# A change to a kernel

A Trainium2 kernel in raw Bass. Each change is traced through the code before it is run; then its result is given, and at the end why.

## The inputs

From the reference program:

~~~python
kernel_name = 'mk_flamingo_gated_d1_seqx_r8_79acd5'
~~~

The reference program's inputs, by name, type and shape:

~~~text
x: float32 [2, 512, 128]
ctx_1024: float32 [2, 154, 128]
g_xattn: float32 [1]
g_ffn: float32 [1]
L0_xattn_Wq: float32 [128, 128]
L0_xattn_Wk: float32 [128, 128]
L0_xattn_Wv: float32 [128, 128]
L0_xattn_Wo: float32 [128, 128]
L0_ffn_Wr: float32 [128, 8]
L0_ffn_W1: float32 [8, 128, 512]
L0_ffn_b1: float32 [8, 512]
L0_ffn_W2: float32 [8, 512, 128]
L0_ffn_b2: float32 [8, 128]
~~~

## The kernel

This version passes the check below. Parts that the changes do not touch are left out, as marked.

~~~python
from contextlib import ExitStack
import concourse.bass as bass
from concourse import mybir
F32 = mybir.dt.float32
F32R = mybir.dt.float32r
BF16 = mybir.dt.bfloat16
F16 = mybir.dt.float16
U32 = mybir.dt.uint32
ALU = mybir.AluOpType
ACT = mybir.ActivationFunctionType
AX = mybir.AxisListType
P = 128
B, S, D = 2, 512, 128
C = 154
H, HD = 16, 8
T = B * S
NT = T // P
QT = S // P
C1 = C - P
CP = P + 32
Q1 = S - P
E, F = 8, 512
FC = F // P
TOPK = 2
CAP = max(1, int(T * 1.25 / E))
SLOTS = TOPK * CAP
# ... lines 27 to 33 left out
OW = HD + 1
NG = 4 * B
VW = 32
SPLIT_FIRST = 6
PRODUCTS = ((0, 0), (0, 1), (1, 0))
PARTS = 3
# ... lines 40 to 43 left out
def build(nc, x, ctxT, gx, gf, wqT, wkT, wvT, woT, wr, w1, b1T, w2, b2, out):
    with ExitStack() as stack:
# ... lines 46 to 49 left out
        def sem(name):
            return stack.enter_context(nc.semaphore(name))
# ... lines 52 to 54 left out
        CT = sb("CT", [P, B, P + 4 * 32])
        WQ, WK, WV, WO = (sb(n, [P, D]) for n in ("WQ", "WK", "WV", "WO"))
        WR = sb("WR", [P, E])
        W1 = sb("W1", [P, 2, F])
        B1 = sb("B1", [P, E, FC])
        W2 = sb("W2", [P, 2, FC, D])
        B2 = sb("B2", [P, E, D])
        G = sb("G", [P, 2])
# ... lines 63 to 67 left out
        block_mask = sb("block_mask", [P, 4])
# ... lines 69 to 74 left out
        fold = sb("fold", [P, 4, OW])
        upto = sb("upto", [P, P], BF16)
        ones = sb("ones", [P, P], BF16)
# ... lines 78 to 94 left out
        q_pack = q_pack_all[:, :].rearrange("p (i b q) -> p i b q", i=4, b=B)
        pack_k = q_pack_all[:, 0:2 * 4 * P].rearrange("p (w i j s d) -> p w i j s d", w=2, i=4, j=4, s=4)
        w1_all = sb("w1_all", [P, E * 2 * F], F32R)
        k_pack = w1_all[:, SPLIT_FIRST * 2 * F:SPLIT_FIRST * 2 * F + 4 * B * CP].rearrange(
            "p (i b k) -> p i b k", i=4, b=B)
        k1 = shared[:, B * H * C:B * H * C + B * 4 * P].rearrange("p (b i j k) -> p b i j k", b=B, i=4, j=4)
        vs = sb("vs", [P, 2 * B, H, PARTS, HD], BF16)
        v0 = sb("v0", [P, B, H, VW], BF16)
        v1 = sb("v1", [P, B, 4, 4, VW], BF16)
        top = sb("top", [P, B, QT, H])
        top2 = sb("top2", [P, QT, H, 4 * HD], BF16)
        p0_all = sb("p0_all", [P, 2 * 4 * S])
        p0 = p0_all[:, :].rearrange("p (t j q) -> p t j q", t=2, j=4)
        p1 = sb("p1", [P, 2, Q1])
# ... lines 109 to 112 left out
        p1_part = sb("p1_part", [P, 2, 2, Q1], F16)
        oT = sb("oT", [P, 2, S])
        v_rest = oT[:, :, :].rearrange("p w (b d) -> p w b d", b=2 * B)
        inv = sb("inv", [P, NG, QT, 4])
        attn = sb("attn", [P, QT, 4, 4, HD])
        attnT = CT[:, :, :].rearrange("p b k -> p (b k)")
        gate = sb("gate", [P, 2])
# ... lines 120 to 139 left out
        w1_part = w1_all[:, :].rearrange("p (e w f) -> p e w f", e=E, w=2)
        w2_low = sb("w2_low", [P, SPLIT_FIRST, 2, FC, D], F32R)
        w2_high = q_pack_all[:, 0:(E - SPLIT_FIRST) * 2 * FC * D].rearrange(
            "p (e w c d) -> p e w c d", e=E - SPLIT_FIRST, w=2, c=FC)
        def w2_part(e):
            return w2_low[:, e] if e < SPLIT_FIRST else w2_high[:, e - SPLIT_FIRST]
        y = p1[:, :, :].rearrange("p t (n d) -> p t n d", d=D)
# ... lines 147 to 151 left out
        av = psum("av", [P, 512])
        turn = [psum(f"turn{n}", [P, 512]) for n in range(2)]
        x_in = [sem(f"x_in{b}") for b in range(B)]
        ctx_in, ctx_rep, wk_in, wv_in, wq_in, wo_in, small_in = (
            sem(n) for n in ("ctx_in", "ctx_rep", "wk_in", "wv_in", "wq_in", "wo_in", "small_in"))
        w_in = [sem(f"w_in{e}") for e in range(E)]
        pool_step = sem("pool_step")
        zero_ready = sem("zero_ready")
        consts1, consts2, consts3 = sem("consts1"), sem("consts2"), sem("consts3")
        laid = sem("laid")
        vec_step = sem("vec_step")
        var_ready, rstd_ready, xn_ready = sem("var_ready"), sem("rstd_ready"), sem("xn_ready")
        kv_ps, kT_ready, v_copied, v_ready = (sem(n) for n in ("kv_ps", "kT_ready", "v_copied", "v_ready"))
        minus_ready, k_packed_ps, k_packed = sem("minus_ready"), sem("k_packed_ps"), sem("k_packed")
        q_packed_ps, q_packed = sem("q_packed_ps"), sem("q_packed")
        kT_split, kTr_first, kTr_ready, k_ready = sem("kT_split"), sem("kTr_first"), sem("kTr_ready"), sem("k_ready")
        xnT_ps, xnT_ready, q_ps, q_high, q_ready = (
            sem(n) for n in ("xnT_ps", "xnT_ready", "q_ps", "q_high", "q_ready"))
# ... lines 170 to 178 stand in the diff
        onehot_ready, slot_ready = sem("onehot_ready"), sem("slot_ready")
        diff_ready, ediff_ready = sem("diff_ready"), sem("ediff_ready")
        sent = sem("sent")
        xs_in = [sem(f"xs_in{e}") for e in range(E)]
        xsT_ps, xsT_ready = sem("xsT_ps"), sem("xsT_ready")
        h_ps, h_ready, h_split = sem("h_ps"), sem("h_ready"), sem("h_split")
        y_ps, y_ready = sem("y_ps"), sem("y_ready")
        back = sem("back")
        yk_in = [sem(f"yk_in{n}") for n in range(4)]
        fin_ready, stored = sem("fin_ready"), sem("stored")
        x_d = x.rearrange("(n p) d -> p n d", p=P)
        out_d = out.rearrange("(n p) d -> p n d", p=P)
        res_d = results.rearrange("(k n p) d -> p k n d", p=P, k=TOPK)
        POST = 5
        NPIECES = 4
        BESIDE = [(6, 0, 1), (7, 0, 3)]
        BEHIND = [(5, 0, 0), (6, 0, 2), (7, 0, 4)]
# ... lines 196 to 214 stand in the diff
            sp.dma_start(X[:, 0:QT, :], x_d[:, 0:QT, :]).then_inc(x_in[0], 16)
            sp.dma_start(CT[:, :, 0:C], ctxT[:, :, 0:C]).then_inc(ctx_in, 16)
            sp.dma_start(CT[:, :, C:CP], ctxT[:, :, 0:CP - C]).then_inc(ctx_in, 16)
            sp.dma_start(X[:, QT:NT, :], x_d[:, QT:NT, :]).then_inc(x_in[1], 16)
            sp.dma_start(WV[:, :], wvT).then_inc(wv_in, 16)
            sp.wait_ge(zero_ready, 1)
            sp.dma_start(slots.rearrange("(p n) r -> p n r", p=P),
                         slot0[:, :].unsqueeze(1).to_broadcast([P, E * SLOTS // P, ROW])).then_inc(laid, 16)
            sp.dma_start(results.rearrange("(p n) d -> p n d", p=P),
                         zeros[:, :].unsqueeze(1).to_broadcast([P, TOPK * T // P, D])).then_inc(laid, 16)
            sp.dma_start(G[:, 0:1], gx.partition_broadcast(P)).then_inc(small_in, 16)
            sp.dma_start(G[:, 1:2], gf.partition_broadcast(P)).then_inc(small_in, 16)
            sp.dma_start(WR[:, :], wr).then_inc(small_in, 16)
            sp.dma_start(B1[:, :, :], b1T).then_inc(small_in, 16)
            sp.dma_start(WO[:, :], woT).then_inc(wo_in, 16)
            sp.dma_start(B2[:, :, :], b2.partition_broadcast(P)).then_inc(wo_in, 16)
            for e in range(E):
                if e >= 2:
                    sp.wait_ge(w_split, e - 1)
                sp.dma_start(W1[:, e % 2, :], w1[e]).then_inc(w_in[e], 16)
                sp.dma_start(W2[:, e % 2, :, :], w2[e].rearrange("(c p) d -> p c d", p=P)).then_inc(w_in[e], 16)
# ... lines 236 to 252 left out
        def _(pool):
            steps = [0]
            def step(ins):
                steps[0] += 1
                ins.then_inc(pool_step, 1)
                pool.wait_ge(pool_step, steps[0])
            pool.memset(zeros[:, :], 0.0)
            step(pool.memset(slot0[:, :], 0.0))
            step(pool.memset(slot0[:, D:D + 1], FAR))
# ... lines 262 to 275 left out
            def packing(dst, part_of):
                for pair, part in enumerate(part_of):
                    m = dst[:, part, :, :, pair, :]
                    last = pool.affine_select(out=m, in_=m, compare_op=ALU.not_equal, fill=1.0, base=0,
                                              pattern=[[-HD, 4], [-32, 4], [-1, HD]], channel_multiplier=1)
                return last
            def root(b, n):
                pool.wait_ge(var_ready, n)
                nc.gpsimd.tensor_tensor(rstd[:, QT * b:QT * b + QT], mean_var[:, QT * b:QT * b + QT, 1],
                                        half[:, 0:QT], ALU.pow).then_inc(rstd_ready, 1)
# ... lines 286 to 290 left out
            for b in range(B):
                pool.tensor_copy(CT[:, b, CP:P + 4 * 32].rearrange("p (j k) -> p j k", k=32),
                                 CT[:, b, P:CP].unsqueeze(1).to_broadcast([P, 3, 32])).then_inc(ctx_rep, 1)
            root(0, 1)
            pool.wait_ge(cleared, 1)
            packing(pack_raw[:, 0], [kp for kp, qp in PRODUCTS]).then_inc(pack_raw_ready, 1)
            packing(pack_raw[:, 1], [qp for kp, qp in PRODUCTS]).then_inc(pack_raw_ready, 1)
            root(1, 2)
            pool.wait_ge(cleared, 2)
            step(pool.memset(v0[:, :, :, PARTS * HD:PARTS * HD + 1], 1.0))
            for j in range(4):
                step(pool.memset(v1[32 * j:32 * j + C1, :, :, j, PARTS * HD:PARTS * HD + 1], 1.0))
            step(pool.memset(block_mask[:, :], 1.0))
            step(pool.affine_select(out=block_mask[:, :], in_=block_mask[:, :], compare_op=ALU.is_ge,
                                    fill=0.0, base=0, pattern=[[-32, 4]], channel_multiplier=1))
            step(pool.affine_select(out=block_mask[:, :], in_=block_mask[:, :], compare_op=ALU.is_ge,
                                    fill=0.0, base=31, pattern=[[32, 4]], channel_multiplier=-1))
            def keys_for_max(b, h0):
                pool.tensor_tensor(kTr[:, b, h0:H],
                                   kT_part[:, 0, b, 0:C].unsqueeze(1).to_broadcast([P, H - h0, C]),
                                   head_mask[:, :, :].rearrange("p i j -> p (i j)")[:, h0:H].unsqueeze(2)
                                   .to_broadcast([P, H - h0, C]), ALU.mult).then_inc(kTr_ready, 1)
            pool.wait_ge(kT_split, 1)
            keys_for_max(0, FIRST_HEADS)
            pool.memset(mask_k1[:, :], 0.0)
            step(pool.memset(mask_k0[:, :], 0.0))
            pool.affine_select(out=mask_k0[:, :], in_=mask_k0[:, :], compare_op=ALU.is_ge, fill=NEG,
                               base=0, pattern=[[1, P]], channel_multiplier=-1)
            for j in range(4):
# ... lines 320 to 344 stand in the diff
                      allow_small_or_imprecise_dtypes=True)
            pool.iota(base[:, :, :], pattern=[[CAP, TOPK], [SLOTS, E]], base=-1, channel_multiplier=0,
                      allow_small_or_imprecise_dtypes=True)
            pool.memset(rows[:, :, D:ROW], 0.0)
            pool.memset(choice_row[:, 0:1], 0.0)
            step(pool.memset(choice_row[:, 1:ST], float(T)))
            step(pool.memset(choice_row[0:CAP - P, 1:2], 0.0))
            pool.iota(rows[:, :, D], pattern=[[P, NT]], base=0, channel_multiplier=1,
                      allow_small_or_imprecise_dtypes=True).then_inc(consts3, 1)
            def split_weights(e):
                pool.wait_ge(w_high, e + 1)
# ... lines 356 to 367 stand in the diff
                        out=slots, out_offset=bass.IndirectOffsetOnAxis(ap=slot_of[:, c:c + 1], axis=0),
                        in_=rows[:, c // TOPK, :], in_offset=None,
                        bounds_check=E * SLOTS - 1, oob_is_err=False).then_inc(sent, 16)
            for e in range(SPLIT_FIRST, E):
                split_weights(e)
            for e in range(E):
                pool.wait_ge(y_ready, e + 1)
# ... lines 375 to 383 left out
        def _(act):
            act.dma_start(WK[:, :], wkT).then_inc(wk_in, 16)
            act.dma_start(WQ[:, :], wqT).then_inc(wq_in, 16)
            act.wait_ge(kv_ps, 1)
            act.activation(kT[:, :, :], sc1[:, 0:B * CP], ACT.Copy).then_inc(kT_ready, 1)
            def turned_rows(b):
                act.wait_ge(xnT_ps, b + 1)
                act.activation(xnT[:, b, :], sc[:, b, :], ACT.Copy).then_inc(xnT_ready, 1)
            def high_queries(b):
                act.wait_ge(q_ps, b + 1)
                act.activation(qT[:, 0, b, :], sc[:, 2 + b, :], ACT.Copy).then_inc(q_high, 1)
            def packing(n):
                act.wait_ge(pack_raw_ready, n + 1)
                act.activation((pack_k, pack_q)[n][:, :, :, :, :, :], pack_raw[:, n], ACT.Copy).then_inc(pack_ready, 1)
            turned_rows(0)
            packing(0)
            high_queries(0)
            act.wait_ge(minus_ready, 1)
            for i in range(4):
# ... lines 403 to 434 stand in the diff
                    act.activation(v0[:, b, :, 0:PARTS * HD], vs[:, b].rearrange("p h s d -> p h (s d)"),
                                   ACT.Copy).then_inc(v_ready, 1)
                for b in range(B):
                    last_keys = vs[:, B + b].rearrange("p (j i) s d -> p i j (s d)", i=4)
                    for j in range(4):
# ... lines 440 to 454 stand in the diff
                    act.wait_ge(sc_full, 3 * g + pair + 1)
                    act.activation(p0[:, t, heads, :], sc[:, heads, :], ACT.Exp, scale=SCALE)
                    act.activation(p0_part[:, t, 0, heads, :], sc[:, heads, :], ACT.Exp,
                                   scale=SCALE).then_inc(sc_free, 1)
# ... lines 459 to 468 stand in the diff
                    high_weights(2 * g - 2)
                    high_weights(2 * g - 1)
            copy_values(NG - 1)
            act.wait_ge(sc_full, 3 * NG)
            for e in range(SPLIT_FIRST, E):
                high_weights(e)
            for b in range(B):
# ... lines 476 to 486 left out
        def _(pe):
            uses, full = [0], [0]
            occupied = [None, None]
            def bank(reader=None):
# ... lines 491 to 498 left out
                return turn[n]
            pe.wait_ge(ctx_in, 32)
            pe.wait_ge(wk_in, 16)
            pe.matmul(sc1[:, 0:B * CP], WK[:, :], CT[:, :, 0:CP], start=True, stop=True).then_inc(kv_ps, 1)
# ... lines 503 to 505 left out
            def turn_rows(b):
                pe.wait_ge(xn_ready, b + 1)
                for t in range(QT):
                    mm = pe.transpose(sc[:, b, t * P:t * P + P], xn[:, QT * b + t, :], identf[:, :])
                mm.then_inc(xnT_ps, 1)
# ... lines 511 to 516 left out
            for i in range(4):
                if i >= 2:
                    pe.wait_ge(k_packed, i - 1)
                for part in range(2):
                    mm = pe.matmul((sc1, av)[i % 2][:, 0:B * CP],
                                   pack_k[:, part, i].rearrange("p j s d -> p (j s d)"),
                                   kT_part[:, part].rearrange("p b k -> p (b k)"), start=(part == 0),
                                   stop=(part == 1))
                mm.then_inc(k_packed_ps, 1)
            def maxima(b, todo):
                for qt, h0, nh, keys in todo:
                    ps = bank()
                    o = ps[:, 0:nh * keys].rearrange("p (h k) -> p h k", h=nh)
                    mm = pe.matmul(o, qT[:, 0, b, qt * P:qt * P + P], kTr[:, b, h0:h0 + nh, 0:keys],
                                   start=True, stop=(qt >= 2), skip_group_check=True)
                    if qt == 0:
                        mm = pe.matmul(o, identb[:, :], mask_q[:, 0:nh, :], start=False, stop=True,
                                       skip_group_check=True)
                    if qt == 1:
                        mm = pe.matmul(o[:, :, P:C], identb[:, :], mask_q[:, 0:nh, 0:C1], start=False,
                                       stop=True, skip_group_check=True)
                    mm.then_inc(turn_full, 1)
            use_of = {}
            def pack_dims(b, i, ps):
                for part in range(2):
                    pe.matmul(ps, pack_q[:, part, i].rearrange("p j s d -> p (j s d)"), qT[:, part, b, :],
                              start=(part == 0), stop=False, skip_group_check=True)
            def pack_maxima(i, ps):
                for t in range(QT):
                    mm = pe.matmul(ps[:, t * P:t * P + P],
# ... lines 547 to 565 stand in the diff
                          start=True, stop=False, skip_group_check=True)
                pe.matmul(sc1[:, 0:32], identb[:, :], mask_k1[:, :], start=False, stop=True,
                          skip_group_check=True).then_inc(sc_full, 1)
            def values(g):
                b, i = divmod(g, 4)
                if g:
                    pe.wait_ge(oT_ready, g)
                for part in range(2):
# ... lines 574 to 584 stand in the diff
                                   skip_group_check=True)
# ... lines 586 to 591 stand in the diff
                    mm = pe.matmul(ps[:, t * w:t * w + w], oT[:, g % 2, t * P:t * P + P],
                                   fold[:, :, :].rearrange("p j d -> p (j d)"), start=(t == 0), stop=True,
                                   skip_group_check=True)
                mm.then_inc(turn_full, 1)
                use_of["fold", g] = full[0]
            def post(b, n):
                if n == 0:
                    pe.wait_ge(turn_free, use_of["fold", 4 * b + 3])
                    ps = bank()
                    for t in range(QT):
                        mm = pe.transpose(ps[:, t * P:t * P + P],
                                          attn[:, t].rearrange("p i j d -> p (i j d)"), identf[:, :])
                if n == 1:
# ... lines 605 to 607 left out
                    for t in range(QT):
                        mm = pe.matmul(ps[:, t * D:t * D + D], attnT[:, t * P:t * P + P], WO[:, :],
                                       start=(t == 0), stop=True, skip_group_check=True)
                if n == 2:
                    pe.wait_ge(rows_ready, b + 1)
                    ps = bank()
                    for t in range(QT):
                        mm = pe.transpose(ps[:, t * P:t * P + P], rows[:, QT * b + t, 0:D], identf[:, :])
                if n == 3:
                    pe.wait_ge(turn_free, use_of[2, b])
                    pe.wait_ge(small_in, 64)
                    ps = bank()
                    for t in range(QT):
                        mm = pe.matmul(ps[:, t * E:t * E + E], rowsT[:, t * P:t * P + P], WR[:, :],
                                       start=(t == 0), stop=True, skip_group_check=True)
                if n == 4:
                    pe.wait_ge(onehot_ready, b + 1)
                    pe.wait_ge(consts3, 2)
                    ps = bank()
                    w = TOPK * E
                    for t in range(QT):
                        at = QT * b + t
                        for s in range(at + 1):
                            mm = pe.matmul(ps[:, t * w:t * w + w], ones[:, :] if s < at else upto[:, :],
                                           onehot[:, s].rearrange("p k e -> p (k e)"),
                                           start=(t == 0 and s == 0), stop=(s == at), skip_group_check=True)
                mm.then_inc(turn_full, 1)
                use_of[n, b] = full[0]
            def pack(g):
                b, i = divmod(g, 4)
                ps = bank((q_packed, g + 1))
# ... lines 639 to 687 stand in the diff
            for n in range(POST):
                post(1, n)
            def gather(e):
                ps = turn[e % 2]
                pe.wait_ge(xs_in[e], 32)
                if e == 0:
                    pe.wait_ge(turn_free, full[0])
                if e > 1:
                    pe.wait_ge(xsT_ready, e - 1)
                for n in range(ST):
                    m = P if n < ST - 1 else LAST
                    mm = pe.transpose(ps[:, n * P:n * P + m], xs[0:m, e, n, 0:D], identf[0:m, 0:m])
                mm.then_inc(xsT_ps, 1)
            def up(e):
                pe.wait_ge(w_split, e + 1)
                pe.wait_ge(xsT_ready, e + 1)
                if e == 0:
                    pe.wait_ge(sc_free, 3 * NG)
                for c in range(FC):
                    if e:
                        pe.wait_ge(h_ready, FC * (e - 1) + c + 1)
                    for wp, xp in PRODUCTS:
                        mm = pe.matmul(sc[:, c, 0:SLOTS], w1_part[:, e, wp, c * P:c * P + P],
                                       xsT[:, e % 2, xp, :], start=(wp == xp == 0), stop=(wp == 1))
                    mm.then_inc(h_ps, 1)
            def down(e):
                ps = (sc1, av)[e % 2]
# ... lines 715 to 717 left out
                for n in range(ST):
                    for c in range(FC):
                        for hp, wp in PRODUCTS:
                            mm = pe.matmul(ps[:, n * D:n * D + D], hT_part[:, e % 2, hp, c, n * P:n * P + P],
                                           w2_part(e)[:, wp, c, :], start=(n == 0 and c == 0 and hp == wp == 0),
                                           stop=(c == FC - 1 and hp == 1), skip_group_check=True)
                mm.then_inc(y_ps, 1)
# ... lines 725 to 733 left out
        def _(dve):
            steps, uses, banks, norms = [0], [0], [0], [0]
            def step(ins):
                steps[0] += 1
                ins.then_inc(vec_step, 1)
                dve.wait_ge(vec_step, steps[0])
            def bank():
                uses[0] += 1
                dve.wait_ge(turn_full, uses[0])
                banks[0] += 1
                return turn[(banks[0] - 1) % 2]
            def pass_bank():
                banks[0] += 1
            def layernorm(b, src, dst, ready):
# ... lines 748 to 758 left out
                for t in tiles:
                    last = dve.tensor_scalar(dst[:, t, 0:D], src[:, t, :], mean_var[:, t, 0:1],
                                             rstd[:, t:t + 1], ALU.subtract, ALU.mult)
                last.then_inc(ready, 1)
            def maxima(b, todo):
                for qt, h0, nh, keys in todo:
                    ps = bank()
                    dve.tensor_reduce(top[:, b, qt, h0:h0 + nh],
                                      ps[:, 0:nh * keys].rearrange("p (h k) -> p h k", h=nh),
                                      AX.X, ALU.max).then_inc(turn_free, 1)
            def split_maxima(g):
                b, i = divmod(g, 4)
                dve.wait_ge(turn_free, uses[0])
                heads = slice(4 * i, 4 * i + 4)
                step(dve.tensor_copy(top2[:, :, heads, 3 * HD], top[:, b, :, heads]))
                dve.tensor_tensor(top2[:, :, heads, 3 * HD + 1], top[:, b, :, heads],
                                  top2[:, :, heads, 3 * HD], ALU.subtract).then_inc(top_ready, 1)
            def low_parts(g):
                t = g % 2
                dve.wait_ge(sc_free, 3 * g + 2)
# ... lines 779 to 786 stand in the diff
                dve.tensor_tensor(attn[:, :, g % 4], ps[:, :, :, 0:HD],
                                  inv[:, g].unsqueeze(3).to_broadcast([P, QT, 4, HD]),
                                  ALU.mult).then_inc(turn_free, 1)
            def copy_turned(dst):
                ps = bank()
                dve.tensor_copy(dst, ps[:, 0:S]).then_inc(turn_free, 1)
            def residual(b):
                tiles = slice(QT * b, QT * b + QT)
                ps = bank()
                dve.wait_ge(gate_ready, 1)
                dve.scalar_tensor_tensor(x1[:, tiles, :].rearrange("p t d -> p (t d)"), ps[:, :], gate[:, 0:1],
                                         X[:, tiles, :].rearrange("p t d -> p (t d)"),
                                         ALU.mult, ALU.add).then_inc(turn_free, 1)
                dve.wait_ge(turn_free, uses[0])
                layernorm(b, x1, rows, rows_ready)
            def choose(b):
# ... lines 803 to 813 left out
                dve.wait_ge(consts3, 2)
                oh = onehot[:, QT * b:QT * b + QT].rearrange("p t k e -> p (t k) e")
                dve.tensor_tensor(oh, expert_no[:, :].unsqueeze(1).to_broadcast([P, QT * TOPK, E]),
                                  chosen[:, :, :].rearrange("p t k -> p (t k)").unsqueeze(2)
                                  .to_broadcast([P, QT * TOPK, E]), ALU.is_equal).then_inc(onehot_ready, 1)
                dve.tensor_tensor(diff[:, QT * b:QT * b + QT], best[:, :, 1], best[:, :, 0],
                                  ALU.subtract).then_inc(diff_ready, 1)
                dve.wait_ge(onehot_ready, b + 1)
                oh4 = oh.rearrange("p (t k) e -> p t (k e)", k=TOPK)
                step(dve.tensor_tensor(picked[:, :, :].rearrange("p (t k) e -> p t (k e)", k=TOPK), oh4,
                                       base[:, :, :].rearrange("p k e -> p (k e)").unsqueeze(1)
                                       .to_broadcast([P, QT, TOPK * E]), ALU.mult))
                step(dve.tensor_reduce(first[:, :], picked[:, :, :], AX.X, ALU.add))
            def place(b):
                ps = bank()
                oh = onehot[:, QT * b:QT * b + QT].rearrange("p t k e -> p (t k) e")
                dve.tensor_tensor(picked[:, :, :], ps[:, 0:QT * TOPK * E].rearrange("p (c e) -> p c e", e=E),
                                  oh, ALU.mult).then_inc(turn_free, 1)
                dve.wait_ge(turn_free, uses[0])
                step(dve.tensor_reduce(rank[:, :], picked[:, :, :], AX.X, ALU.add))
                dve.tensor_scalar(over[:, :], rank[:, :], float(CAP), FAR, ALU.is_gt, ALU.mult)
# ... lines 835 to 846 left out
            dve.tensor_tensor(kT_part[:, 1], kT[:, :, :], kT_part[:, 0], ALU.subtract).then_inc(kT_split, 1)
            dve.tensor_tensor(kTr[:, 0, 0:FIRST_HEADS],
                              kT_part[:, 0, 0, 0:C].unsqueeze(1).to_broadcast([P, FIRST_HEADS, C]),
                              head_mask[:, :, :].rearrange("p i j -> p (i j)")[:, 0:FIRST_HEADS].unsqueeze(2)
                              .to_broadcast([P, FIRST_HEADS, C]), ALU.mult).then_inc(kTr_first, 1)
# ... lines 852 to 854 left out
            def low_queries(b):
                dve.wait_ge(q_high, b + 1)
                dve.tensor_tensor(qT[:, 1, b, :], sc[:, 2 + b, :], qT[:, 0, b, :],
                                  ALU.subtract).then_inc(q_ready, 1)
            low_queries(0)
            dve.wait_ge(cleared, 3)
            maxima(0, maxima_todo[0])
# ... lines 862 to 864 left out
            def after(b, n):
                if n == 0:
                    copy_turned(attnT[:, :])
                if n == 1:
                    residual(b)
                if n == 2:
                    copy_turned(rowsT[:, :])
                if n == 3:
                    choose(b)
# ... lines 874 to 889 stand in the diff
                    if when == g:
                        after(b, n)
            for n in range(POST):
                after(1, n)
            dve.wait_ge(ediff_ready, B)
            step(dve.tensor_scalar(weight[:, :, 1], ediff[:, :], 1.0, None, ALU.add))
            step(dve.reciprocal(diff[:, :], weight[:, :, 1]))
            step(dve.tensor_scalar(weight[:, :, 0], diff[:, :], gate[:, 1:2], None, ALU.mult))
            step(dve.tensor_tensor(weight[:, :, 1], weight[:, :, 0], ediff[:, :], ALU.mult))
            def slots_turned(e):
# ... lines 900 to 902 left out
                ps = turn[e % 2][:, 0:SLOTS]
                step(dve.tensor_copy(xsT[:, e % 2, 0, :], ps))
                dve.tensor_tensor(xsT[:, e % 2, 1, :], ps, xsT[:, e % 2, 0, :], ALU.subtract).then_inc(xsT_ready, 1)
                dve.tensor_tensor(result_of[:, e, 0:ST - 1], xs[:, e, 0:ST - 1, D], choice_row[:, 0:ST - 1],
                                  ALU.add)
                dve.tensor_tensor(result_of[0:LAST, e, ST - 1:ST], xs[0:LAST, e, ST - 1, D:D + 1],
                                  choice_row[0:LAST, ST - 1:ST], ALU.add)
            def results_out(e):
                ps = (sc1, av)[e % 2]
# ... lines 912 to 914 left out
                full = (ST - 1) * D
                dve.tensor_tensor(y[:, e % 2, 0:ST - 1, :], ps[:, 0:full].rearrange("p (n d) -> p n d", d=D),
                                  B2[:, e, :].unsqueeze(1).to_broadcast([P, ST - 1, D]), ALU.add)
                dve.tensor_tensor(y[0:LAST, e % 2, ST - 1, :], ps[0:LAST, full:full + D], B2[0:LAST, e, :],
                                  ALU.add).then_inc(y_ready, 1)
            def split_hidden(e):
# ... lines 921 to 923 left out
                for c in range(0, FC, 2):
# ... lines 925 to 927 left out
                    dve.tensor_tensor(hT_part[:, t, 1, c:c + 2, 0:SLOTS], h, hT_part[:, t, 0, c:c + 2, 0:SLOTS],
                                      ALU.subtract).then_inc(h_split, 1)
# ... lines 930 to 940 left out
            for c in range(NPIECES):
                dve.wait_ge(yk_in[c], 32)
                for k in range(TOPK):
                    for t in range(n * c, n * c + n):
                        last = dve.scalar_tensor_tensor(fin[:, t, :], yk[:, k, t, :], weight[:, t, k:k + 1],
                                                        (fin if k else x1)[:, t, :], ALU.mult, ALU.add)
# ... lines 947 to 950 left out
def kernel(x, ctx_1024, g_xattn, g_ffn, L0_xattn_Wq, L0_xattn_Wk, L0_xattn_Wv, L0_xattn_Wo,
# ... lines 952 to 973 left out
    for name, a in arrays.items():
        arrays[name] = a = np.ascontiguousarray(a)
        args.append(nc.dram_tensor(name, a.shape, mybir.dt.from_np(a.dtype), kind="ExternalInput").ap())
# ... lines 977 to 980 left out
~~~

## The check

Each version is built for the chip and then run in the instruction-level simulator with its race detector on. The run must end, and the outputs must be finite and agree with the reference within bounds. A version can fail by a data race, a semaphore race, a deadlock, NaN or inf, wrong values, a read of memory that it has not written, or a refusal by the build. The simulator fills memory that was never written with NaN and refuses most reads of bytes that still belong to an earlier tile. The race detector takes semaphore waits and drains, with what follows from them, as order. Queue order serves between TensorE's matmuls and transposes, except in the row-tile case below; on another engine it does not order a compute instruction's write after an earlier compute instruction's read, whatever the distance. It also counts as data races, when nothing orders them, two engines on one PSUM bank and 32-partition quadrant, reads included; two matmuls from different row tiles of one tiling mode into one bank and quadrant; and two Pool instructions in which different Q7 cores both read or both write the same 16 partitions, the cores being counted from each operand's start partition. A wait on an engine's compute instruction covers its earlier compute instructions. Most reads of SBUF or PSUM bytes last written under another tensor's name are refused, padding included.

## Change 1, to the kernel above

~~~diff
--- before.py
+++ after.py
@@ -170,9 +170,10 @@
         turn_full, turn_free = sem("turn_full"), sem("turn_free")
         top_ready, pack_raw_ready, pack_ready = sem("top_ready"), sem("pack_raw_ready"), sem("pack_ready")
         sc_full, sc_free, pv_done = sem("sc_full"), sem("sc_free"), sem("pv_done")
-        p_low = sem("p_low")
+        p_low, p1_low = sem("p_low"), sem("p1_low")
         oT_ready = sem("oT_ready")
         w_high, w_split = sem("w_high"), sem("w_split")
+        fold_made = sem("fold_made")
         cleared, v_part, v_left = sem("cleared"), sem("v_part"), sem("v_left")
         gate_ready = sem("gate_ready")
         rows_ready = sem("rows_ready")
@@ -196,19 +197,18 @@
         maxima_todo = [[(qt, *h) for qt in range(QT) for h in groups_of_heads(qt) if h[0] // 4 == i]
                        for i in range(4)]
         FIRST_HEADS = 6
-        pack_turn = [len(maxima_todo[0])]
-        used = pack_turn[0] + 1
-        for g in range(NG - 1):
-            used += len(maxima_todo[(g + 1) % 4]) + sum(when == g for when, _, _ in BESIDE)
-            pack_turn.append(used)
-            used += 1 + (g >= 2) + sum(when == g for when, _, _ in BEHIND)
-        fold_use, used = [], len(maxima_todo[0])
+        def maxima_beside(g, n):
+            return maxima_todo[(g + 1) % 4][2 * n:2 * n + 2] if g + 1 < NG else []
+        turns = len(maxima_todo[0]) * ["maximum"] + [("pack", 0)]
         for g in range(NG + 2):
-            used += (len(maxima_todo[(g + 1) % 4]) if g + 1 < NG else 0) + sum(when == g for when, _, _ in BESIDE)
-            if g >= 2:
-                used += 1
-                fold_use.append(used)
-            used += sum(when == g for when, _, _ in BEHIND)
+            turns += ["maximum" for n in range(3) for _ in maxima_beside(g, n)]
+            turns += [("fold", g - 2)] if g >= 2 else []
+            turns += ["maximum" for _ in maxima_beside(g, 3)]
+            turns += ["after" for when, _, _ in BESIDE if when == g]
+            turns += [("pack", g + 1)] if g + 1 < NG else []
+            turns += ["after" for when, _, _ in BEHIND if when == g]
+        def fold_use(g):
+            return sum(t[0] != "pack" for t in turns[:turns.index(("fold", g)) + 1])
         block = stack.enter_context(nc.Block())
         @block.sync
         def _(sp):
@@ -320,25 +320,25 @@
                 m = mask_k1[32 * j:32 * j + 32, :]
                 step(pool.affine_select(out=m, in_=m, compare_op=ALU.is_ge, fill=NEG, base=0,
                                         pattern=[[1, 32]], channel_multiplier=-1))
+            pool.memset(ones[:, :], 1.0).then_inc(consts3, 1)
+            pool.wait_ge(k_packed, 4)
+            for b in range(B):
+                pool.wait_ge(v_part, b + 1)
+                pool.tensor_tensor(v_rest[:, b].rearrange("p b (h d) -> p b h d", h=H),
+                                   v_rest[:, 1 - b].rearrange("p b (h d) -> p b h d", h=H),
+                                   vs[:, :, :, b, :], ALU.subtract).then_inc(v_left, 1)
+                pool.tensor_tensor(k1[:, b], k_pack[:, :, b, P:CP].unsqueeze(2).to_broadcast([P, 4, 4, 32]),
+                                   block_mask[:, :].unsqueeze(1).unsqueeze(3).to_broadcast([P, 4, 4, 32]),
+                                   ALU.mult).then_inc(k_ready, 1)
             step(pool.memset(fold[:, :, :], 0.0))
             for part in range(PARTS + 1):
                 cols = fold[:, :, 0:HD] if part < PARTS else fold[:, :, HD:OW]
                 step(pool.affine_select(out=cols, in_=cols, compare_op=ALU.not_equal, fill=1.0,
                                         base=-HD * part, pattern=[[-32, 4], [-1, HD if part < PARTS else 1]],
                                         channel_multiplier=1))
-            pool.memset(ones[:, :], 1.0).then_inc(consts3, 1)
-            pool.wait_ge(k_packed, 4)
-            for b in range(B):
-                pool.tensor_tensor(k1[:, b], k_pack[:, :, b, P:CP].unsqueeze(2).to_broadcast([P, 4, 4, 32]),
-                                   block_mask[:, :].unsqueeze(1).unsqueeze(3).to_broadcast([P, 4, 4, 32]),
-                                   ALU.mult).then_inc(k_ready, 1)
-            for part in range(PARTS - 1):
-                pool.wait_ge(v_part, part + 1)
-                pool.tensor_tensor(v_rest[:, part % 2].rearrange("p b (h d) -> p b h d", h=H),
-                                   v_rest[:, (part + 1) % 2].rearrange("p b (h d) -> p b h d", h=H),
-                                   vs[:, :, :, part, :], ALU.subtract).then_inc(v_left, 1)
+            pool.memset(upto[:, :], 1.0).then_inc(fold_made, 1)
             keys_for_max(1, 0)
-            step(pool.memset(upto[:, :], 1.0))
+            pool.wait_ge(fold_made, 1)
             pool.affine_select(out=upto[:, :], in_=upto[:, :], compare_op=ALU.is_ge, fill=0.0,
                                base=0, pattern=[[1, P]], channel_multiplier=-1)
             pool.iota(expert_no[:, :], pattern=[[1, E]], base=0, channel_multiplier=0,
@@ -356,12 +356,22 @@
                 for w, part in ((W1[:, e % 2], w1_part[:, e]), (W2[:, e % 2], w2_part(e))):
                     last = pool.tensor_tensor(part[:, 1], w, part[:, 0], ALU.subtract)
                 last.then_inc(w_split, 1)
-            for e in range(SPLIT_FIRST):
-                split_weights(e)
+            for g in range(NG):
+                if g == 6:
+                    root(0, 3)
+                t = g % 2
+                pool.wait_ge(sc_free, 3 * g + 3)
+                if g >= 2:
+                    pool.wait_ge(pv_done, g - 1)
+                pool.tensor_tensor(p1_part[:, t, 1], p1[:, t], p1_part[:, t, 0], ALU.subtract).then_inc(p1_low, 1)
+                if 1 <= g < 4:
+                    split_weights(2 * g - 2)
+                    split_weights(2 * g - 1)
             pool.wait_ge(laid, 32)
             pool.wait_ge(consts3, 2)
             for b in range(B):
-                root(b, 3 + b)
+                if b == 1:
+                    root(1, 4)
                 pool.wait_ge(slot_ready, b + 1)
                 for c in range(QT * TOPK * b, QT * TOPK * (b + 1)):
                     nc.gpsimd.indirect_dma_start(
@@ -403,32 +413,15 @@
                 act.wait_ge(k_packed_ps, i + 1)
                 act.activation(k_pack[:, i], (sc1, av)[i % 2][:, 0:B * CP].rearrange("p (b k) -> p b k", b=B),
                                ACT.Identity, bias=minus_one[:, :]).then_inc(k_packed, 1)
-            turned_rows(1)
-            packing(1)
-            high_queries(1)
-            def pack(g):
-                act.wait_ge(q_packed_ps, g + 1)
-                act.activation(q_pack[:, g % 4, g // 4, :], turn[pack_turn[g] % 2][:, :],
-                               ACT.Copy).then_inc(q_packed, 1)
-            act.wait_ge(k_packed, 4)
-            pack(0)
-            act.wait_ge(small_in, 64)
-            act.activation(gate[:, :], G[:, :], ACT.Tanh).then_inc(gate_ready, 1)
-            def high_weights(e):
-                act.wait_ge(w_in[e], 32)
-                act.activation(w1_part[:, e, 0], W1[:, e % 2], ACT.Copy)
-                act.activation(w2_part(e)[:, 0], W2[:, e % 2], ACT.Copy).then_inc(w_high, 1)
-            def values():
-                act.wait_ge(kv_ps, 2)
-                act.activation(v_rest[:, 1].rearrange("p b d -> p (b d)"), av[:, :], ACT.Copy).then_inc(v_copied, 1)
-                for part in range(PARTS):
-                    if part == 0:
-                        act.wait_ge(v_copied, 1)
-                    else:
-                        act.wait_ge(v_left, part)
-                    act.activation(vs[:, :, :, part, :],
-                                   v_rest[:, (part + 1) % 2].rearrange("p b (h d) -> p b h d", h=H),
-                                   ACT.Copy).then_inc(v_part, 1)
+            def split_values(part):
+                if part:
+                    act.wait_ge(v_left, part)
+                else:
+                    act.wait_ge(v_copied, 1)
+                act.activation(vs[:, :, :, part, :],
+                               v_rest[:, (part + 1) % 2].rearrange("p b (h d) -> p b h d", h=H),
+                               ACT.Copy).then_inc(v_part, 1)
+            def place_values():
                 act.wait_ge(v_part, PARTS)
                 act.wait_ge(consts3, 1)
                 for b in range(B):
@@ -440,15 +433,36 @@
                         q = slice(32 * j, 32 * j + C1)
                         act.activation(v1[q, b, :, j, 0:PARTS * HD], last_keys[q, :, j, :],
                                        ACT.Copy).then_inc(v_ready, 1)
+            turned_rows(1)
+            packing(1)
+            act.wait_ge(kv_ps, 2)
+            act.activation(v_rest[:, 1].rearrange("p b d -> p (b d)"), av[:, :],
+                           ACT.Copy).then_inc(v_copied, 1)
+            split_values(0)
+            high_queries(1)
+            def pack(g):
+                act.wait_ge(q_packed_ps, g + 1)
+                act.activation(q_pack[:, g % 4, g // 4, :], turn[turns.index(("pack", g)) % 2][:, :],
+                               ACT.Copy).then_inc(q_packed, 1)
+            act.wait_ge(k_packed, 4)
+            pack(0)
+            split_values(1)
+            act.wait_ge(small_in, 64)
+            act.activation(gate[:, :], G[:, :], ACT.Tanh).then_inc(gate_ready, 1)
+            def high_weights(e):
+                act.wait_ge(w_in[e], 32)
+                act.activation(w1_part[:, e, 0], W1[:, e % 2], ACT.Copy)
+                act.activation(w2_part(e)[:, 0], W2[:, e % 2], ACT.Copy).then_inc(w_high, 1)
             def copy_values(g):
                 act.wait_ge(pv_done, g + 1)
                 if g >= 2:
-                    act.wait_ge(turn_full, fold_use[g - 2])
+                    act.wait_ge(turn_full, fold_use(g - 2))
                 act.activation(oT[:, g % 2, :], av[:, :], ACT.Copy).then_inc(oT_ready, 1)
             for g in range(NG):
                 t = g % 2
                 if g >= 2:
-                    act.wait_ge(p_low, 2 * g - 2)
+                    act.wait_ge(p_low, g - 1)
+                    act.wait_ge(p1_low, g - 1)
                     act.wait_ge(pv_done, g - 1)
                 for pair in range(2):
                     heads = slice(2 * pair, 2 * pair + 2)
@@ -459,10 +473,11 @@
                 act.wait_ge(sc_full, 3 * g + 3)
                 act.activation(p1[:, t, :], sc1[:, 0:Q1], ACT.Exp, scale=SCALE)
                 act.activation(p1_part[:, t, 0, :], sc1[:, 0:Q1], ACT.Exp, scale=SCALE).then_inc(sc_free, 1)
-                if g == 0:
-                    values()
                 if g + 1 < NG:
                     pack(g + 1)
+                if g == 0:
+                    split_values(2)
+                    place_values()
                 if g >= 1:
                     copy_values(g - 1)
                 if 1 <= g < 4:
@@ -547,19 +562,20 @@
                                    top2[:, t, 4 * i:4 * i + 4, :].rearrange("p j s -> p (j s)"), identb[:, :],
                                    start=False, stop=True, skip_group_check=True)
                 return mm
-            def scores(g):
+            def scores(g, pair):
                 b, i = divmod(g, 4)
                 pe.wait_ge(q_packed, g + 1)
-                for j in range(4):
-                    if g and j % 2 == 0:
-                        pe.wait_ge(sc_free, 3 * g - 2 + j // 2)
+                if g:
+                    pe.wait_ge(sc_free, 3 * g - 2 + pair)
+                for j in (2 * pair, 2 * pair + 1):
                     q = slice(32 * j, 32 * j + 32)
                     pe.matmul(sc[:, j, :], k_pack[q, i, b, 0:P], q_pack[q, i, b, :], start=True, stop=False,
                               skip_group_check=True)
                     mm = pe.matmul(sc[:, j, 0:P], identb[:, :], mask_k0[:, :], start=False, stop=True,
                                    skip_group_check=True)
-                    if j % 2:
-                        mm.then_inc(sc_full, 1)
+                mm.then_inc(sc_full, 1)
+            def last_scores(g):
+                b, i = divmod(g, 4)
                 if g:
                     pe.wait_ge(sc_free, 3 * g)
                 pe.matmul(sc1[:, 0:Q1], k1[:, b, i].rearrange("p j k -> p (j k)"), q_pack[:, i, b, P:S],
@@ -574,11 +590,12 @@
                     if part == 0:
                         pe.wait_ge(sc_free, 3 * g + 3)
                     else:
-                        pe.wait_ge(p_low, 2 * g + 2)
+                        pe.wait_ge(p_low, g + 1)
                     for j in range(4):
                         pe.matmul(av[32 * j:32 * j + VW, :], v0[:, b, 4 * j + i, :],
                                   p0_part[:, g % 2, part, j, :], start=(part == 0), stop=False,
                                   skip_group_check=True)
+                pe.wait_ge(p1_low, g + 1)
                 for part in range(2):
                     mm = pe.matmul(av[:, P:S], v1[:, b, i].rearrange("p j d -> p (j d)"),
                                    p1_part[:, g % 2, part, :], start=False, stop=(part == 1),
@@ -586,6 +603,7 @@
                 mm.then_inc(pv_done, 1)
             def fold_parts(g):
                 pe.wait_ge(oT_ready, g + 1)
+                pe.wait_ge(fold_made, 1)
                 ps = bank()
                 w = 4 * OW
                 for t in range(QT):
@@ -639,49 +657,54 @@
                 pack_dims(b, i, ps[:, :])
                 pe.wait_ge(top_ready, g + 1)
                 pack_maxima(i, ps).then_inc(q_packed_ps, 1)
+            def project_values():
+                pe.wait_ge(wv_in, 16)
+                pe.wait_ge(ctx_rep, B)
+                pe.wait_ge(k_packed, 4)
+                for b in range(B):
+                    pe.matmul(av[:, b * D:b * D + D], CT[:, b, 0:P], WV[:, :], start=(b == 0), stop=True,
+                              skip_group_check=True)
+                for b in range(B):
+                    mm = pe.matmul(av[:, (B + b) * D:(B + b) * D + D], CT[:, b, P:P + 128], WV[:, :],
+                                   start=False, stop=True, skip_group_check=True)
+                mm.then_inc(kv_ps, 1)
             turn_rows(1)
             pe.wait_ge(consts2, 1)
             pe.wait_ge(kTr_first, 1)
             pe.wait_ge(q_high, 1)
-            maxima(0, maxima_todo[0])
+            maxima(0, maxima_todo[0][:3])
+            project_values()
+            maxima(0, maxima_todo[0][3:])
             queries(1)
             pe.wait_ge(pack_ready, 2)
             pe.wait_ge(q_ready, 1)
             pack(0)
-            pe.wait_ge(wv_in, 16)
-            pe.wait_ge(ctx_rep, B)
-            pe.wait_ge(k_packed, 4)
-            for b in range(B):
-                pe.matmul(av[:, b * D:b * D + D], CT[:, b, 0:P], WV[:, :], start=(b == 0), stop=True,
-                          skip_group_check=True)
-            for b in range(B):
-                mm = pe.matmul(av[:, (B + b) * D:(B + b) * D + D], CT[:, b, P:P + 128], WV[:, :],
-                               start=False, stop=True, skip_group_check=True)
-            mm.then_inc(kv_ps, 1)
             pe.wait_ge(k_ready, 1)
             pe.wait_ge(consts3, 1)
             pe.wait_ge(q_ready, 2)
             for g in range(NG + 2):
-                if g < NG:
-                    scores(g)
-                if g < NG:
-                    if g + 1 in (1, 4):
-                        pe.wait_ge(kTr_ready, 1 if g + 1 == 1 else 2)
-                    if g + 1 < NG:
-                        maxima((g + 1) // 4, maxima_todo[(g + 1) % 4])
+                if g + 1 in (1, 4):
+                    pe.wait_ge(kTr_ready, 1 if g + 1 == 1 else 2)
+                for n in range(3):
+                    if g < NG and n < 2:
+                        scores(g, n)
+                    elif g < NG:
+                        last_scores(g)
+                    maxima((g + 1) // 4, maxima_beside(g, n))
+                if g >= 2:
+                    fold_parts(g - 2)
+                maxima((g + 1) // 4, maxima_beside(g, 3))
                 for when, b, n in BESIDE:
                     if when == g:
                         post(b, n)
+                if g == 1:
+                    pe.wait_ge(v_ready, 5 * B)
+                if 1 <= g <= NG:
+                    values(g - 1)
                 if g + 1 < NG:
                     pack(g + 1)
                 if g == 3:
                     pe.wait_ge(k_ready, 2)
-                if g >= 2:
-                    fold_parts(g - 2)
-                if g == 1:
-                    pe.wait_ge(v_ready, 5 * B)
-                if 1 <= g <= NG:
-                    values(g - 1)
                 for when, b, n in BEHIND:
                     if when == g:
                         post(b, n)
@@ -779,8 +802,6 @@
                 if g >= 2:
                     dve.wait_ge(pv_done, g - 1)
                 dve.tensor_tensor(p0_part[:, t, 1], p0[:, t], p0_part[:, t, 0], ALU.subtract).then_inc(p_low, 1)
-                dve.wait_ge(sc_free, 3 * g + 3)
-                dve.tensor_tensor(p1_part[:, t, 1], p1[:, t], p1_part[:, t, 0], ALU.subtract).then_inc(p_low, 1)
             def normalise(g):
                 ps = bank()[:, 0:QT * 4 * OW].rearrange("p (t j d) -> p t j d", t=QT, j=4)
                 step(dve.reciprocal(inv[:, g], ps[:, :, :, HD]))
@@ -874,16 +895,18 @@
                 if n == 4:
                     place(b)
             for g in range(NG + 2):
+                for n in range(3):
+                    maxima((g + 1) // 4, maxima_beside(g, n))
+                if g >= 2:
+                    normalise(g - 2)
                 if g + 1 < NG:
-                    maxima((g + 1) // 4, maxima_todo[(g + 1) % 4])
+                    maxima((g + 1) // 4, maxima_beside(g, 3))
                     split_maxima(g + 1)
                 for when, b, n in BESIDE:
                     if when == g:
                         after(b, n)
                 if g + 1 < NG:
                     pass_bank()
-                if g >= 2:
-                    normalise(g - 2)
                 if g < NG:
                     low_parts(g)
                 for when, b, n in BEHIND:
~~~

### Trace

**1. Hunks in order.**
- Semaphores: adds `p1_low` and `fold_made`.
- Bank bookkeeping: `pack_turn` and `fold_use` become the list `turns`, `maxima_beside` (slices of two) and `fold_use(g)`.
- Pool constants: `ones` earlier, value remainders interleaved with `k1`, `fold` later, `upto` memset carries `fold_made`.
- Pool main: an eight-trip loop takes over the `p1_part` low half, with weight splits in trips 1 to 3 and `root(0, 3)` at trip 6.
- ACT: `values()` becomes `split_values` and `place_values`; waits on `p_low` recounted.
- PE: `scores` in two halves plus `last_scores`; `values` and `fold_parts` wait on new semaphores; `project_values` moves inside the first maxima; loop reordered.
- DVE: the `p1_part` subtraction goes; `normalise` moves between maxima slices.

**2. Do the slices cover every maximum?** `maxima_beside(g, n)` for n = 0..3 covers eight entries. `groups_of_heads` is not printed. Keys of 154 put three heads in 512 columns, and `FIRST_HEADS = 6` fits starts 0, 3, 6, 9, 12, 14. With four heads for qt = 0, lists have 1 + 3·2 = 7, 4, 4 and 7 entries. Seven is below eight, so nothing is dropped. For g + 1 ≥ NG the slice is empty, so `(g + 1) // 4 = 2` is never indexed.

**3. Do three engines agree on turn banks?** PE per trip: slices 0, 1, 2, `fold_parts(g - 2)`, slice 3, BESIDE, `pack(g + 1)`, BEHIND. `turns` has that order. DVE runs slices 0 to 2, `normalise(g - 2)`, slice 3, BESIDE, `pass_bank()`, BEHIND. Pack 0 has index 7, bank 1, after seven maxima on banks 0, 1, ..., 0. Trip 0 has four maxima (8..11), then pack 1 at 12, bank 0; DVE has counted 7, its unseen startup pass for pack 0, and 4. The old code gave `pack_turn[0] = 7` under the same convention. `fold_use` excludes packs, matching `turn_full`, which packs do not increment. In trips 8 and 9 only folds remain. Agreement holds.

**4. Startup: can the earlier value projection deadlock?** PE does three maxima, then `project_values` waits `wv_in`, `ctx_rep` 2 and `k_packed` 4. ACT emits `k_packed` before `turned_rows(1)`; Pool emits `ctx_rep` long before its `k_packed` wait. DVE frees the first maxima without needing ACT's later work. ACT waits `kv_ps` 2, copies av, does `split_values(0)`, then `high_queries(1)`, which needs PE's `queries(1)` after the remaining maxima; those need only DVE. No cycle. Bank av: ACT's last k_pack read (i = 3) is closed by `k_packed` 4, and `values(0)` writes av only after `v_ready` 10.

**5. Value remainders.** ACT part 0 reads `v_rest[:, 1]`, gives `v_part` 1. Pool b = 0 writes `v_rest[:, 0]`, gives `v_left` 1. ACT part 1, after `pack(0)`, waits that, reads half 0, gives `v_part` 2. Pool b = 1 waits 2 and overwrites half 1; both earlier readers are covered, ACT by its order under `v_part` 2 and Pool's own read by `v_left` 1 behind it. ACT part 2 waits `v_left` 2 and reads half 1. `pack(0)` depends on `top_ready` 1 and PE, not on `k_ready`, so Pool's hold does not circle back. PE's `k_ready` 1 needs only `v_part` 1. `k_ready` 2 is waited at g = 3, before `last_scores(4)` first reads `k1[:, 1]`.
Later `oT` writes by `copy_values(0)` follow `pv_done` 1, behind `v_ready` 10, behind `place_values`.

**6. Moved `fold`.** Does any reader precede it? Only `fold_parts` reads it, after `pe.wait_ge(fold_made, 1)`. Each affine_select is stepped, and the `upto` memset follows on Pool. Pool also waits `fold_made` before overwriting `upto`; PE reads `upto` after `consts3` 2, signalled later. `mask_k1` is stepped before the `ones` memset that gives `consts3` 1.

**7. `p1_part` on Pool.** The operands are SBUF tensors, fp32 minus fp16 into fp16, all starting at partition 0, so each core keeps its 16 partitions and no PSUM is touched.
- Trip 0: `sc_free` 3 follows both ACT exponentials; `p1_low` becomes 1; `values(0)` waits 1.
- Trip 2: `pv_done` 1 says `values(0)` finished with slot 0.
- Trip 7: `sc_free` 24, `pv_done` 6.
ACT in trip g waits `p1_low` g - 1, the subtraction of trip g - 2, before overwriting that slot of p1 and p1_part. `p_low` now rises once per trip: ACT waits g - 1, PE g + 1, matching `low_parts`.
The name `y` views p1, written by DVE in `results_out`. Is that after Pool's last read? `values(7)` waited `p1_low` 8, and DVE's later waits on PE's folds (`turn_full`) carry it.

**8. Weight splits inside the Pool loop.** In trip 1 Pool gives `p1_low` 2, then waits `w_high` 1 and 2. ACT trip 1 reaches these after `pack(2)` and `copy_values(0)`; PE's `pack(2)` follows `values(0)`, needing `p1_low` 1. Both are given. ACT trip 2 needs `w_in[2]` and `w_in[3]`, loaded after `w_split` 1 and 2 from Pool trip 1. ACT trip 3 needs `w_split` 3 and 4 from Pool trip 2; its `pack(4)` needs `values(2)`, thus `p1_low` 3, given at the head of Pool trip 2. Elements 6 and 7 come after the loops.

**9. `root(0, 3)` at trip 6.** It waits `var_ready` 3 from `residual(0)` at DVE trip 6. Does that need `p1_low` 7? PE reaches `post(0, 1)` in trip 6 before `values(5)`. Before it stand scores 6 (`q_packed` 7, `sc_free` 18) and `fold_parts(4)` (`oT_ready` 5). The latter needs `values(4)`, `p1_low` 5; Pool has already given 6. DVE then waits for rstd, and Pool returns it. `root(1, 4)` follows the b = 0 scatter, whose `slot_ready` 1 comes from DVE trip 7. No cycle.

**10. PE halves and the steady loop.** `scores(g, pair)` waits `sc_free` 3g - 2 + pair, 1 and 2 at g = 1, then `last_scores` waits 3. Increments of `sc_full` keep order: pair 0, pair 1, sc1. ACT's `copy_values(g)` waits `pv_done` g + 1 and the fold of g - 2; PE issues that fold in trip g, before `values(g)` in trip g + 1. At the end, `copy_values(7)` needs fold 5 (trip 7) and `values(7)` (trip 8); fold 7 in trip 9 waits `oT_ready` 8. `normalise(4)` overwrites attn after trip 5's `after(0, 0)` waited for PE's transposes.
Each `j` keeps its own sc bank and row tile as before, so the split puts no new row tile into a bank. The Trainium skill says matmuls start and complete in program order, so the last `mm` carries the pair.

**11. Weighing.** No fault was found. Unprinted lines (`bank`, layernorm, DVE startup) limit certainty. The riskiest new access is Pool's read of p1 and write of `p1_part`, closed by `act.wait_ge(p1_low, g - 1)` and `pe.wait_ge(p1_low, g + 1)`. The forecast is that the version will pass.

Verdict before the run: it passes the check (chance of passing: 90 in 100).

### Result

The version passed the check.

## Why change 1 passed

A near version failed with a data race:

~~~text
PsumBankConflict: PSUM bank conflict (core 0): DVE READ(turn0) and the earlier PE WRITE(turn0) both use PSUM bank 6, partitions 0-31, and nothing orders them: the earlier instruction is PE instruction #129 and engine DVE is only synchronized with PE instructions through #117.
Prior Instruction I-929 :  PE Matmult out=[dt.float32@turn0_set:[[512, 128], [1, 512]]] in=[dt.float32r@q_all_set+1024:[[2048, 128], [1, 512]], dt.float32r@pack_q_set+896:[[1024, 128], [1, 128]]] start_tensor_calc=False stop_tensor_calc=False tile_size=(128, 128) tile_position=(0, 0) 
[cut]
~~~

From that version to this one:

~~~diff
--- before.py
+++ after.py
@@ -896,6 +896,10 @@
                     place(b)
             for g in range(NG + 2):
+                for n in range(3):
+                    maxima((g + 1) // 4, maxima_beside(g, n))
+                if g >= 2:
+                    normalise(g - 2)
                 if g + 1 < NG:
-                    maxima((g + 1) // 4, maxima_todo[(g + 1) % 4])
+                    maxima((g + 1) // 4, maxima_beside(g, 3))
                     split_maxima(g + 1)
                 for when, b, n in BESIDE:
@@ -904,6 +908,4 @@
                 if g + 1 < NG:
                     pass_bank()
-                if g >= 2:
-                    normalise(g - 2)
                 if g < NG:
                     low_parts(g)
~~~

The easiest place to break is the count of turn banks, which PE, DVE and ACT keep separately. A pack takes a bank without raising `turn_full`. `groups_of_heads` is not printed. Lists of 7, 4, 4 and 7 maxima are inferred, and the message's bank agrees.

On PE, trip 2 has six maxima (uses 18 to 23), fold 0 (24), one maximum (25) and pack 3 (26, `turn0`). DVE matches this with `normalise(g - 2)` before `maxima((g + 1) // 4, maxima_beside(g, 3))`, then `pass_bank()`.

The near version kept all seven maxima first and `normalise` after `pass_bank()`. Its seventh maximum then took the fold's bank, 25 was passed, and `normalise(0)` took 26. Its `turn_full` wait was met by the last maximum, not by pack 3.

The message names that PE write: `pack_q_set+896` is part 1, i = 3, and `q_all_set+1024` is part 1, b = 0. This is `pack_dims` of pack 3 on `turn0`. The DVE instruction is not shown, but the numbers fit the reciprocal in `normalise(0)`: with #117 as the last maximum, the ten matmuls of `values(1)` and the two of `pack_dims` are #118 to #129.

The deciding rule comes from the message and the PSUM page: two engines on one bank and quadrant must be ordered.

On a chip. No chip run of this version is shown, and a pass in the simulator leaves that open.

The trace in hindsight. Step 3 decided it: it compares the PE order and `turns` with the DVE order, and the DVE order is where the near version differs. Its numbers stop at trip 0. Trip 2, the first with a fold, was not counted; there the uses are 24 for the fold, 25 for the last maximum and 26 for the pack.

Step 5 is false where it says `k_ready` 1 "needs only `v_part` 1": Pool also waits `k_packed` 4 and, earlier, `kT_split` 1. ACT gives `k_packed` before the value work, so nothing changes.

Step 2 infers the list lengths from an unprinted function, and step 3 relies on DVE's "unseen startup pass". The pass settles both doubts as far as bank agreement in the simulator.

To carry over. When uses of a rotating PSUM pair are reordered, number every use on each engine through the first trip that contains every kind. Include uses that take a bank without raising the shared semaphore.
